# A change to a kernel

A Trainium2 kernel in raw Bass. Each change is traced through the code before it is run; then its result is given, and at the end why.

## The inputs

From the reference program:

~~~python
kernel_name = 'mk_seq_preln_d2_jaxref_r8_1abd85'
~~~

The reference program's inputs, by name, type and shape:

~~~text
L0_attn_z: float32 [2, 1024, 128]
L0_attn_wq: float32 [128, 64]
L0_attn_wk: float32 [128, 64]
L0_attn_wv: float32 [128, 64]
L0_attn_fcq_w: float32 [64, 1024]
L0_attn_fcq_b: float32 [1024]
L0_attn_fck_w: float32 [64, 1024]
L0_attn_fck_b: float32 [1024]
L0_attn_fcv_w: float32 [64, 1024]
L0_attn_fcv_b: float32 [1024]
L0_attn_fco_w: float32 [1024, 128]
L0_attn_fco_b: float32 [128]
L0_ffn_router_w: float32 [8, 128]
L0_ffn_up_proj: float32 [8, 128, 256]
L0_ffn_down_proj: float32 [8, 128, 128]
L1_attn_W_kv_down: float32 [128, 128]
L1_attn_W_k_up: float32 [128, 128]
L1_attn_W_v_up: float32 [128, 128]
L1_attn_W_q: float32 [128, 128]
L1_attn_W_q_rope: float32 [128, 32]
L1_attn_W_k_rope: float32 [128, 32]
L1_attn_W_o: float32 [128, 128]
L1_ffn_Wr1: float32 [128, 32]
L1_ffn_br1: float32 [32]
L1_ffn_Wr2: float32 [32, 8]
L1_ffn_br2: float32 [8]
L1_ffn_Ws1: float32 [128, 512]
L1_ffn_bs1: float32 [512]
L1_ffn_Ws2: float32 [512, 128]
L1_ffn_bs2: float32 [128]
L1_ffn_We1: float32 [8, 128, 512]
L1_ffn_be1: float32 [8, 512]
L1_ffn_We2: float32 [8, 512, 128]
L1_ffn_be2: float32 [8, 128]
~~~

## The kernel

This version passes the check below. Parts that the changes do not touch are left out, as marked.

~~~python
import numpy as np
from contextlib import ExitStack
import concourse.bass as bass
from concourse import mybir
F32 = mybir.dt.float32
F32R = mybir.dt.float32r
U32 = mybir.dt.uint32
ACT = mybir.ActivationFunctionType
ALU = mybir.AluOpType
AX = mybir.AxisListType
ds, ts = bass.ds, bass.ts
P = 128
E = 128
B, T = 2, 1024
N = B * T
NT = N // P
TT = T // P
BLK = 512
NBLK = N // BLK
TPB = BLK // P
# ... lines 21 to 25 left out
H1, D1, DR = 16, 8, 32
QUADS = H1 // 4
STEPS1 = B * QUADS
SCALE1 = float(D1 + DR) ** -0.5
# ... lines 30 to 36 left out
        ins = nc.vector.bn_stats(m.stats[:, t, :], m.x[:, t, :])
# ... lines 38 to 40 left out
        ins = nc.vector.bn_aggr(m.mv[:, t, :], m.stats[:, t, :])
# ... lines 42 to 52 left out
        at = TPB * j + t
        ins = nc.vector.tensor_scalar(m.xn[:, j % 2, t, :], m.x[:, at, :], m.mv[:, at, 0:1], m.rstd[:, at:at + 1],
                                      ALU.subtract, ALU.mult)
# ... lines 56 to 61 left out
        ins = nc.tensor.transpose(tr[j % 2][:, ts(t, P)], m.xn[:, j % 2, t, :], m.ident[:, :])
# ... lines 63 to 71 left out
        def sb(name, shape, dt=F32):
            return ctx.enter_context(nc.sbuf_tensor(name, shape, dt))
# ... lines 74 to 82 left out
        one = sb("one", [D0, 1])
# ... lines 84 to 96 left out
        def sem(name):
            return m.ctx.enter_context(nc.semaphore(name))
# ... lines 99 to 110 left out
        def product(a):
            return wc[:, a, 0:len(groups[a]) * (D0 + 1)].rearrange("p (h c) -> p h c", c=D0 + 1)
# ... lines 113 to 265 left out
    for kt in range(TT):
# ... lines 267 to 283 left out
RING = 3
def ring_of_pairs():
    tiles = [("UNIT", u) for u in range(len(in_psum(FIRST_UNITS)))]
# ... lines 287 to 289 left out
                tiles.append(("ST", 2 * TT * n + 2 * rest[0] + rest[1]))
            elif what == "UNIT" and rest[0] not in "rn":
                tiles.append(("UNIT", place(n, tuple(rest))))
    last = first_of(STEPS0)
    return tiles + [("UNIT", last), ("UNIT", last + 1)]
LAST_UNITS = [("l", 0), ("r", 0), ("n", 0), ("g", 0)]
def l0_attention(nc, m, d):
    with ExitStack() as ctx:
        def sb(name, shape, dt=F32):
            return ctx.enter_context(nc.sbuf_tensor(name, shape, dt))
        def sem(name):
            return m.ctx.enter_context(nc.semaphore(name))
        R2 = range(2)
        qq = [[sb(f"qq{a}{h}", [P, T], F32R) for h in R2] for a in R2]
        q2 = [[sb(f"q2_{a}{h}", [P, T], F32R) for h in R2] for a in R2]
        prob = [sb(f"prob{s}", [P, 2, T]) for s in range(4)]
        psum_k = [sb(f"psum_k{a}", [P, 2, T]) for a in R2]
        ut = sb("ut", [P, T])
# ... lines 308 to 313 left out
        mx = sb("mx", [P, 2, 2, TT])
        mmax = sb("mmax", [P, 2, TT])
        tcol = sb("tcol", [2 * TT, P])
        mrow = sb("mrow", [2 * TT, P], F32R)
        pv = ctx.enter_context(nc.psum_tensor("pv", [P, T], F32))
        pair = [ctx.enter_context(nc.psum_tensor(f"pair{i}", [P, 2, BLK], F32)) for i in range(RING)]
        tiles = ring_of_pairs()
        turn = {tile: i for i, tile in enumerate(tiles)}
        def buffer(kind, at):
            return pair[turn[(kind, at)] % RING]
        def await_buffer(pe, kind, at):
            i = turn[(kind, at)]
            if i >= RING:
                before, count = tiles[i - RING]
                pe.wait_ge(exp_done if before == "ST" else read, count + 1)
        cleared = sem("cleared")
        row_loaded, sums_moved, inv_ready = sem("row_loaded"), sem("sums_moved"), sem("inv_ready")
        filled, read = sem("work_filled"), sem("work_read")
        hi_done, mmax_ready = sem("hi_done"), sem("mmax_ready")
        st_filled, exp_done, pv_done, ut_ready = sem("st_filled"), sem("exp_done"), sem("pv_done"), sem("ut_ready")
        summed, norm_done = sem("summed"), sem("norm_done")
        block = ctx.enter_context(nc.Block())
        def batch(k):
            return T * (k // PAIRS)
# ... lines 338 to 405 left out
            def project(k, j, u):
                act.wait_ge(filled, u + 1)
                for h in R2:
                    head = 2 * (k % PAIRS) + h
                    nc.scalar.activation(qq[k % 2][h][:, ts(j, BLK)], buffer("UNIT", u)[:, h, :], ACT.Identity,
                                         bias=m.q_bias[:, head:head + 1]).then_inc(hi_done, 1)
            def keep_product(s, j):
                act.wait_ge(pv_done, 2 * TT * s + 2 * (TT - 1) + j + 1)
                if s:
                    act.wait_ge(norm_done, s)
                nc.scalar.copy(ut[:, ts(j, BLK)], pv[:, ts(j, BLK)]).then_inc(ut_ready, 1)
# ... lines 417 to 482 left out
            def run(units, base, done, ahead):
                seen = 0
                for kind, x in units:
                    unit(kind, x, base + seen, done if kind in "lrng" else ahead)
                    seen += kind not in "rn"
# ... lines 488 to 493 left out
        def _(pe):
# ... lines 495 to 529 left out
            def product(s, kt, j):
                pe.wait_ge(exp_done, 2 * TT * s + 2 * kt + j + 1)
                if kt == 0 and s:
                    pe.wait_ge(ut_ready, 2 * (s - 1) + j + 1)
                for h in R2:
                    ins = nc.tensor.matmul(pv[D0 * h:D0 * (h + 1), ts(j, BLK)], m.c_all[:, TT * (s // PAIRS) + kt, :],
                                           prob[kt % 4][:, h, ts(j, BLK)],
                                           start=(kt == 0), stop=(kt == TT - 1))
                ins.then_inc(pv_done, 1)
# ... lines 539 to 541 left out
            for n in range(STEPS0):
                for what, *rest in step_script(n):
# ... lines 544 to 550 left out
                    else:
# ... lines 552 to 557 left out
                        for h in R2:
                            buf = buffer("ST", at)[:, h, :]
# ... lines 560 to 572 left out
        def sem(name):
            return m.ctx.enter_context(nc.semaphore(name))
# ... lines 575 to 606 left out
def split_chunks(m):
    width = 9 * P
# ... lines 609 to 612 left out
        for at in range(0, size, width):
# ... lines 614 to 619 left out
def router(nc, m, d, layer, w_dram, w1_dram, b1_dram, b2_dram):
    L = str(layer)
    with ExitStack() as ctx:
        def sb(name, shape, dt=F32):
            return ctx.enter_context(nc.sbuf_tensor(name + "_r" + L, shape, dt))
        def sem(name):
            return m.ctx.enter_context(nc.semaphore(name + "_r" + L))
# ... lines 627 to 643 left out
        loaded, m.ln_step, m.std_ready = sem("loaded"), sem("ln_step"), sem("std_ready")
        xn_ready, transposed, xt_ready = sem("xn_ready"), sem("transposed"), sem("xt_ready")
        hid_filled, hid_ready, logits_done = sem("hid_filled"), sem("hid_ready"), sem("logits_done")
        step, shifted, exp_done, gate_ready = sem("step"), sem("shifted"), sem("exp_done"), sem("gate_ready")
# ... lines 648 to 682 left out
        def _(v):
            count = [0]
# ... lines 685 to 766 left out
        def _(pe):
            pe.wait_ge(loaded, 16 * n_loads)
            transpose_block(nc, pe, m, 0, tr, xn_ready, xt_ready, transposed)
            for j in range(NBLK):
# ... lines 771 to 779 left out
                src = m.xt_all if layer == 0 else hr
# ... lines 781 to 788 left out
def experts0(nc, m, d):
    with ExitStack() as ctx:
        def sb(name, shape, dt=F32):
            return ctx.enter_context(nc.sbuf_tensor(name, shape, dt))
        def pb(name, shape):
            return ctx.enter_context(nc.psum_tensor(name, shape, F32))
        def sem(name):
            return m.ctx.enter_context(nc.semaphore(name))
# ... lines 797 to 800 left out
        rest = [sb(f"hid0_rest{i}", [P, BLK], F32R) for i in range(R)]
# ... lines 802 to 814 left out
        def _(pe):
            with pe.Fori(0, NBLK) as j:
# ... lines 817 to 822 left out
                for e in range(NEXP):
                    if e >= 2:
                        pe.wait_ge(hid_done, NEXP * j + e - 1)
                    for half, h in ((0, h1), (1, h2)):
                        part = ts(half, P)
# ... lines 828 to 865 left out
        def _(v):
            with v.Fori(0, NBLK) as j:
                v.wait_ge(m.spread, 16 * (j + 1))
                for e in range(NEXP):
                    at = NEXP * j + e
# ... lines 871 to 882 left out
def l1_prologue(nc, m, d):
    with ExitStack() as ctx:
        def sb(name, shape, dt=F32):
            return ctx.enter_context(nc.sbuf_tensor(name, shape, dt))
        def pb(name, shape):
            return ctx.enter_context(nc.psum_tensor(name, shape, F32))
        def sem(name):
            return m.ctx.enter_context(nc.semaphore(name))
# ... lines 891 to 896 left out
        ca, cb, rot, low = ([sb(f"{n}{i}", [P, BLK]) for i in range(2)] for n in ("ca", "cb", "rot", "low"))
        hi = [sb(f"hi1_{i}", [P, BLK], F32R) for i in range(2)]
# ... lines 899 to 903 left out
        loaded, m.ln_step, m.std_ready = sem("loaded1"), sem("ln_step1"), sem("std_ready1")
# ... lines 905 to 908 left out
        cleared, m_ready = sem("v_cleared"), sem("m_ready")
# ... lines 910 to 919 left out
        def _(pool):
            nc.gpsimd.memset(v_rows, 0.0).then_inc(cleared, 1)
            pool.wait_ge(cleared, 1)
            nc.gpsimd.memset(v_rows[:, :, D1:D1 + 1], 1.0).then_inc(cleared, 1)
        @block.vector
        def _(v):
            layernorm_statistics(nc, v, m)
            def rotate(u):
# ... lines 928 to 932 left out
                nc.vector.tensor_tensor(cb[u % 2][:, :], rp[u % 2][1][:, :], cs[:, 1, pos], ALU.mult).then_inc(r_read, 1)
# ... lines 934 to 936 left out
            def pack(u):
                v.wait_ge(hi_ready, u + 1)
                _, dst, n = rotary[u % 2]
# ... lines 940 to 944 left out
            v.wait_ge(loaded, 16 * 8)
            v.wait_ge(cleared, 2)
            nc.vector.tensor_copy(m.identr[:, :], m.ident[:, :])
            nc.vector.tensor_copy(m.maskr[:, :, :], masks[:, :, :]).then_inc(m_ready, 1)
            for j in range(NBLK):
# ... lines 950 to 955 left out
                for t in range(TPB):
                    ins = nc.vector.tensor_copy(m.v_all[:, j // 2, :, TPB * (j % 2) + t, :, 0:D1],
                                                vp[:, t, :].rearrange("p (q g d) -> p q g d", q=QUADS, d=D1))
# ... lines 959 to 963 left out
        def _(act):
            deviation(nc, act, m)
            def copy_xt(j):
                act.wait_ge(transposed, j + 1)
                nc.scalar.copy(m.xt_all[:, ts(j, BLK)], tr[j % 2][:, :]).then_inc(xt_ready, 1)
            copy_xt(0)
            act.wait_ge(loaded, 16 * 8)
            for j in range(NBLK):
# ... lines 972 to 974 left out
                nc.scalar.copy(m.ck_all[:, ts(j, BLK)], ckp[:, :]).then_inc(ck_ready, 1)
                for u in (2 * j, 2 * j + 1):
# ... lines 977 to 980 left out
                    nc.scalar.activation(low[u % 2][:, :], rot[u % 2][:, :], ACT.Copy, scale=m.coef[:, c:c + 1])
                    nc.scalar.copy(hi[u % 2][:, :], rot[u % 2][:, :]).then_inc(hi_ready, 1)
        @block.tensor
        def _(pe):
            transpose_block(nc, pe, m, 0, tr, xn_ready, xt_ready, transposed)
            pe.wait_ge(loaded, 16 * 8)
            for j in range(NBLK):
# ... lines 988 to 992 left out
                nc.tensor.matmul(ckp[:, :], wkv[:, :], m.xt_all[:, ts(j, BLK)], start=True, stop=True
                                 ).then_inc(ck_filled, 1)
                for u in (2 * j, 2 * j + 1):
                    if u % 2:
                        pe.wait_ge(ck_ready, j + 1)
                        if j:
                            pe.wait_ge(v_read, j)
                        for t in range(TPB):
                            ins = nc.tensor.matmul(vp[:, t, :], m.ck_all[:, ts(TPB * j + t, P)], wv[:, :],
                                                   start=True, stop=True)
                        ins.then_inc(v_filled, 1)
                    if u >= 2:
                        pe.wait_ge(r_read, u - 1)
                    src, _, n = rotary[u % 2]
                    for s in range(2):
# ... lines 1008 to 1064 stand in the diff
            return ctx.enter_context(nc.sbuf_tensor(name, shape, dt))
        def sem(name):
            return m.ctx.enter_context(nc.semaphore(name))
        R2, R4 = range(2), range(4)
        HEAD = 3 * DR
# ... lines 1070 to 1367 stand in the diff
        at = [ctx.enter_context(nc.sbuf_tensor(f"at{i}", [P, BLK], F32)) for i in range(2)]
        tr = [ctx.enter_context(nc.psum_tensor(f"tr_o{i}", [P, BLK], F32)) for i in range(2)]
        out = [ctx.enter_context(nc.psum_tensor(f"out_o{i}", [P, TPB, E], F32)) for i in range(2)]
        def sem(name):
            return m.ctx.enter_context(nc.semaphore(name))
        loaded, transposed, at_ready, out_filled, added = (sem("wo_loaded"), sem("tr_o"), sem("at_ready"),
                                                           sem("out_filled"), sem("added_o"))
        block = ctx.enter_context(nc.Block())
        @block.sync
        def _(sp):
            sp.dma_start(wo[:, :], d["wo"]).then_inc(loaded, 16)
        @block.tensor
        def _(pe):
            pe.wait_ge(loaded, 16)
            for j in range(NBLK):
                if j >= 2:
                    pe.wait_ge(at_ready, j - 1)
                for t in range(TPB):
                    src = m.attn[:, TPB * j + t, :, :, :].rearrange("p a b c -> p (a b c)")
                    ins = nc.tensor.transpose(tr[j % 2][:, ts(t, P)], src, m.ident[:, :])
# ... lines 1388 to 1391 left out
                for t in range(TPB):
                    ins = nc.tensor.matmul(out[j % 2][:, t, :], at[j % 2][:, ts(t, P)], wo[:, :], start=True, stop=True)
                ins.then_inc(out_filled, 1)
        @block.scalar
        def _(act):
            for j in range(NBLK):
# ... lines 1398 to 1400 left out
                nc.scalar.copy(at[j % 2][:, :], tr[j % 2][:, :]).then_inc(at_ready, 1)
        @block.vector
        def _(v):
            for j in range(NBLK):
                v.wait_ge(out_filled, j + 1)
                xs = m.x[:, TPB * j:TPB * (j + 1), :]
                nc.vector.tensor_tensor(xs, out[j % 2][:, :, :], xs, ALU.add).then_inc(added, 1)
def experts1(nc, m, d):
    with ExitStack() as ctx:
        def sb(name, shape, dt=F32):
            return ctx.enter_context(nc.sbuf_tensor(name, shape, dt))
        def pb(name, shape):
            return ctx.enter_context(nc.psum_tensor(name, shape, F32))
        def sem(name):
            return m.ctx.enter_context(nc.semaphore(name))
# ... lines 1416 to 1419 left out
        rest = [sb(f"silu1_rest{i}", [P, BLK], F32R) for i in range(R)]
# ... lines 1421 to 1430 left out
        def rest_of(eng, engine, j, u):
            eng.wait_ge(lead_done, UNITS * j + u + 1)
# ... lines 1433 to 1506 left out
def build(nc, d):
    with ExitStack() as ctx:
        m = Mem()
        m.ctx = ctx
        def sb(name, shape, dt=F32):
            return ctx.enter_context(nc.sbuf_tensor(name, shape, dt))
        m.x = sb("x", [P, NT, E])
        m.ident = sb("ident", [P, P])
# ... lines 1515 to 1560 left out
        with ExitStack() as layer:
# ... lines 1562 to 1572 left out
            loaded = ctx.enter_context(nc.semaphore("biases1_loaded"))
# ... lines 1574 to 1581 left out
def kernel(**inputs):
# ... lines 1583 to 1610 left out
        for at, rest in ((2, row // 32 == 1), (4, row // 32 == 2),
                         (6, row % 32 // 8 == 1), (8, row % 32 // 8 == 2)):
# ... lines 1613 to 1619 left out
    wq, wk, wv = i["L0_attn_wq"], i["L0_attn_wk"], i["L0_attn_wv"]
# ... lines 1621 to 1659 left out
    ins, feed = {}, {}
# ... lines 1661 to 1663 left out
        ins[name] = nc.dram_tensor("in_" + name, a.shape, _mybir.dt.float32, kind="ExternalInput").ap()
# ... lines 1665 to 1672 left out
~~~

## The check

Each version is built for the chip and then run in the instruction-level simulator with its race detector on. The run must end, and the outputs must be finite and agree with the reference within bounds. A version can fail by a data race, a semaphore race, a deadlock, NaN or inf, wrong values, a read of memory that it has not written, or a refusal by the build. The simulator fills memory that was never written with NaN and refuses most reads of bytes that still belong to an earlier tile. The race detector takes semaphore waits and drains, with what follows from them, as order. Queue order serves between TensorE's matmuls and transposes, except in the row-tile case below; on another engine it does not order a compute instruction's write after an earlier compute instruction's read, whatever the distance. It also counts as data races, when nothing orders them, two engines on one PSUM bank and 32-partition quadrant, reads included; two matmuls from different row tiles of one tiling mode into one bank and quadrant; and two Pool instructions in which different Q7 cores both read or both write the same 16 partitions, the cores being counted from each operand's start partition. A wait on an engine's compute instruction covers its earlier compute instructions. Most reads of SBUF or PSUM bytes last written under another tensor's name are refused, padding included.

## Change 1, to the kernel above

~~~diff
--- before.py
+++ after.py
@@ -1008,57 +1008,62 @@
                         ins = nc.tensor.matmul(rp[u % 2][s][:, :], wrope[:, 2 * n + s, :], src[:, ts(j, BLK)],
                                                start=True, stop=True)
                     ins.then_inc(r_filled, 1)
-def s_pieces():
+def s_width(t):
+    return (t + 1) * P
+EARLY1 = [("e", t, pair) for t in range(TPB) for pair in range(2)]
+def late_of(pair):
+    return [("s", t, 2 * pair + h) for h in range(2) for t in range(TPB, TT)] + [("m", pair, 0)]
+def units1(k_next, k_project, k_done):
+    left = [[("k", 0, 0)] * k_project, [("q", 0, 0)] * k_project, [("t", 0, 0)] * k_done]
     out = []
-    for t in range(TT):
-        width = (t + 1) * P
-        if width <= BLK:
-            out.append((t, 0, width, True))
-        else:
-            out += [(t, 0, BLK, False), (t, BLK, width - BLK, True)]
+    for i, unit in enumerate(EARLY1 * k_next or left[2]):
+        out.append(unit)
+        if k_next and i in (1, 3, 5):
+            out += left[(i - 1) // 2]
+    if k_next:
+        out += late_of(0) + late_of(1)
     return out
-PIECES = s_pieces()
-EARLY = [u for u in range(len(PIECES)) if PIECES[u][0] < TPB]
-LATE = [u for u in range(len(PIECES)) if PIECES[u][0] >= TPB]
-def s_early(first, last):
-    return [("s", g, u) for g in range(4) for u in EARLY][first:last]
-def s_late():
-    out = [("s", g, u) for g in range(4) for u in LATE]
-    for g in range(3):
-        out.insert(len(LATE) * (g + 1) + 2 + g, ("m", g, 0))
-    return out + [("m", 3, 0)]
-PROJ1 = [("k", 0, 0), ("q", 0, 0), ("k", 0, 1), ("q", 0, 1)]
-START1 = PROJ1 + s_early(0, None) + PROJ1 + s_late()
-NEXT1 = (PROJ1[:1] + s_early(0, 2) + PROJ1[1:2] + s_early(2, 8) + PROJ1[2:3] + s_early(8, 10) + PROJ1[3:]
-         + s_early(10, None) + s_late())
-FINISH1 = [("t", 0, 0), ("t", 0, 1)]
-FULL1 = FINISH1 + NEXT1
-AT_TILE = [8, 8, 8, 8, 7, 7, 6, 5]
-def before_last_projection(units, seen):
-    same = [i for i in range(seen) if units[i][0] == units[seen][0]]
-    return same[-1] if same else None
-def quads_ahead(units, seen):
-    kind = units[seen][0]
-    return 1 + (kind in "kq" and not (units is START1 and seen < len(PROJ1)))
-def script1(units):
-    left, out = list(units), []
+START1 = [("k", 0, 0), ("q", 0, 0), ("k", 1, 0), ("q", 1, 0)] + units1(True, False, False)
+def units_of1(n):
+    return units1(n + 1 < STEPS1, n + 2 < STEPS1, n > 0)
+AT_TILE = [6, 6, 5, 5, 4, 3, 0, 0]
+def q_pieces(kt):
+    lo = P * kt
+    return [(lo, BLK), (BLK, T)] if lo < BLK else [(lo, T)]
+def script1(n):
+    left, out = units_of1(n), []
     for kt in range(TT):
         parts = [("ST", kt, g) for g in range(4)]
         if kt:
-            parts += [("PV", kt - 1, n) for n in range(len(q_pieces(kt - 1)))]
-        for n, part in enumerate(parts):
+            parts += [("PV", kt - 1, x) for x in range(len(q_pieces(kt - 1)))]
+        elif n:
+            parts.append(("PV", -1, 0))
+        for x, part in enumerate(parts):
             out.append(part)
-            for _ in range(AT_TILE[kt] * (n + 1) // len(parts) - AT_TILE[kt] * n // len(parts)):
+            for _ in range(AT_TILE[kt] * (x + 1) // len(parts) - AT_TILE[kt] * x // len(parts)):
                 if left:
                     out.append(("UNIT",) + left.pop(0))
-    out.append(("PV", TT - 1, 0))
     return out + [("UNIT",) + u for u in left]
-def units_before1(n):
-    at_0 = len(START1)
-    return at_0 if isinstance(n, int) and n == 0 else at_0 + len(NEXT1) + len(FULL1) * (n - 1)
-def q_pieces(kt):
-    lo = P * kt
-    return [(lo, BLK), (BLK, T)] if lo < BLK else [(lo, T)]
+def first_of1(n):
+    return len(START1) + sum(len(units_of1(s)) for s in range(n))
+def place1(n, unit):
+    if n < 0:
+        return START1.index(unit)
+    return first_of1(n) + units_of1(n).index(unit)
+def ring_of_pairs1():
+    tiles = [("UNIT", u) for u in range(len(START1))]
+    for n in range(STEPS1):
+        for what, *rest in script1(n):
+            if what == "ST":
+                tiles.append(("ST", 4 * (TT * n + rest[0]) + rest[1]))
+            elif what == "UNIT":
+                tiles.append(("UNIT", place1(n, tuple(rest))))
+    return tiles + [("UNIT", first_of1(STEPS1))]
+def projected_by(k, kind):
+    return place1(-1, (kind, k, 0)) if k < 2 else place1(k - 2, (kind, 0, 0))
+ROPE_FILLS = [k for k in range(STEPS1) if k % QUADS < 2]
+def rope_fills(k):
+    return len([f for f in ROPE_FILLS if f <= k])
 def l1_attention(nc, m, d):
     with ExitStack() as ctx:
         def sb(name, shape, dt=F32):
@@ -1070,298 +1075,271 @@
         ROW = HEAD + 3 * D1
         kk = [sb(f"l1_kk{a}", [P, 4, T], F32R) for a in R2]
         qq = [sb(f"l1_qq{a}", [P, 4, T], F32R) for a in R2]
-        wk, wq = sb("l1_wk", [P, P]), sb("l1_wq", [P, P])
-        val = [sb(f"l1_v{a}", [P, TT, 4, 32]) for a in R2]
         prob = [sb(f"l1_prob{s}", [P, 4, T]) for s in R2]
         low = [sb(f"l1_low{i}", [P, BLK]) for i in R2]
         hi = [sb(f"l1_hi{i}", [P, BLK], F32R) for i in R2]
         head = [sb(f"l1_head{s}", [P, T], F32R) for s in R2]
         ut = sb("l1_ut", [P, T])
-        mx = sb("l1_mx", [P, 4, TT, 2])
-        mmax = sb("l1_mmax", [P, 4, TT])
-        negm = sb("l1_negm", [P, 4, TT])
-        mrow = [sb(f"l1_mrow{g}", [TT, P], F32R) for g in R4]
-        rs = sb("l1_rs", [P, 2, TPB, 4])
-        st = [ctx.enter_context(nc.psum_tensor(f"l1_st{h}", [P, T], F32)) for h in R2]
+        mx = sb("l1_mx", [P, 4, TT])
+        mrow = [sb(f"l1_mrow{pair}", [2 * TT, P], F32R) for pair in R2]
+        rs = sb("l1_rs", [P, TT, 4])
         pv = ctx.enter_context(nc.psum_tensor("l1_pv", [P, T], F32))
-        work = [ctx.enter_context(nc.psum_tensor(f"l1_work{h}", [P, BLK], F32)) for h in R2]
-        start_work = work + [st[h][:, ts(j, BLK)] for h in R2 for j in R2]
-        cleared = sem("cleared1")
-        w_loaded = sem("l1_w_loaded")
-        val_loaded, rope_copied = [sem(f"val_loaded{a}") for a in R2], sem("rope_copied")
-        rope_loaded, k_loaded, q_loaded = ([[sem(f"{name}_loaded{a}{j}") for j in R2] for a in R2]
-                                           for name in ("rope", "k", "q"))
-        row_loaded = [sem(f"row_loaded1{g}") for g in R4]
-        filled, read, halves = sem("work_filled1"), sem("work_read1"), sem("halves")
-        negm_ready, mmax_ready, rs_ready = sem("negm_ready1"), sem("mmax_ready1"), sem("rs_ready")
+        pair = [ctx.enter_context(nc.psum_tensor(f"l1_pair{i}", [P, T], F32)) for i in range(RING)]
+        tiles = ring_of_pairs1()
+        turn = {tile: i for i, tile in enumerate(tiles)}
+        project_units = {projected_by(k, kind): 4 * k + 2 * (kind == "q") + 2 for k in range(STEPS1) for kind in "kq"}
+        evict_units = [u for u in range(first_of1(STEPS1) + 1) if u not in project_units]
+        read_count = {u: i + 1 for i, u in enumerate(evict_units)}
+        cleared, rope_copied, pv_cleared = sem("cleared1"), sem("rope_copied"), sem("pv_cleared1")
+        rope_loaded, heads_loaded = ([sem(f"{name}_loaded1{j}") for j in R2] for name in ("rope", "heads"))
+        row_loaded = [sem(f"row_loaded1{x}") for x in R2]
+        filled, read, halves, headed = sem("work_filled1"), sem("work_read1"), sem("halves"), sem("headed")
+        rs_ready = sem("rs_ready")
         st_filled, exp_done, pv_done, ut_ready = sem("st_filled1"), sem("exp_done1"), sem("pv_done1"), sem("ut_ready1")
         block = ctx.enter_context(nc.Block())
-        def steps(eng, step):
-            step(0, 0, True, False)
-            with eng.Fori(0, (STEPS1 - 2) // 2) as i:
-                step(2 * i + 1, 1, False, False)
-                step(2 * i + 2, 0, False, False)
-            step(STEPS1 - 1, 1, False, True)
-        def units_of(first, last):
-            return NEXT1 if first else FINISH1 if last else FULL1
-        def at_unit(first, last, kind, j):
-            return [u[0] == kind and u[2] == j for u in units_of(first, last)].index(True)
-        def even_of(first, par):
-            return (len(START1) + (0 if first else len(NEXT1) + (1 + par) * len(FULL1))) % 2
+        def batch(k):
+            return T * (k // QUADS)
+        def buffer(kind, at):
+            return pair[turn[(kind, at)] % RING]
+        def await_buffer(pe, kind, at):
+            i = turn[(kind, at)]
+            if i >= RING:
+                before, count = tiles[i - RING]
+                if before == "ST":
+                    pe.wait_ge(exp_done, count + 1)
+                elif count in project_units:
+                    pe.wait_ge(halves, project_units[count])
+                else:
+                    pe.wait_ge(read, read_count[count])
         @block.sync
         def _(sp):
-            v_steps = m.v_all[:, :, :, :, :, :].rearrange("p b q t g d -> p (b q t g) d")
-            def load_weights(k):
-                sp.dma_start(wk[:, :], m.wk_all[:, k % QUADS, :]).then_inc(w_loaded, 16)
-                sp.dma_start(wq[:, :], m.wq_all[:, k % QUADS, :]).then_inc(w_loaded, 16)
-            def load_values(k, par):
-                sp.dma_start(val[par][:, :, :, 0:2 * D1].rearrange("p t g d -> p (t g) d"),
-                             v_steps[:, ds(TT * 4 * k, TT * 4), :]
-                             ).then_inc(val_loaded[par], 16)
-            def load_rows(k, par, j):
-                load_heads(par, j)
-                load_rope(k, par, j)
-            def load_heads(par, j):
+            def load_heads(k, j):
                 half = ts(j, BLK)
-                for dst, src, loaded in ((kk, head[0], k_loaded), (qq, head[1], q_loaded)):
+                if k:
+                    sp.wait_ge(heads_loaded[j], 128 * k)
+                sp.wait_ge(headed, 4 * k + 2 + j + 1)
+                for dst, src in ((kk, head[0]), (qq, head[1])):
                     for h in R4:
-                        sp.dma_start(dst[par][HEAD:P, h, half].bitcast(F32),
-                                     src[32 * h:32 * (h + 1), half].bitcast(F32)).then_inc(loaded[par][j], 16)
-            def load_rope(k, par, j):
-                sp.dma_start(qq[par][0:HEAD, :, ts(j, BLK)].bitcast(F32),
-                             m.qr[0:HEAD, ds(T * (k // QUADS % B) + BLK * j, BLK)].unsqueeze(1)
-                             .to_broadcast([HEAD, 4, BLK]).bitcast(F32)).then_inc(rope_loaded[par][j], 16)
-            def max_rows(par, units, base):
-                seen = 0
-                for kind, g, j in units:
-                    if kind == "m":
-                        sp.wait_ge(read, base + seen + 1)
-                        sp.dma_start(qq[par][ROW:ROW + 1, g, :].bitcast(F32), mrow[g][:, :].bitcast(F32)
-                                     ).then_inc(row_loaded[g], 16)
-                    seen += 1
-            load_weights(0)
-            load_rope(0, 0, 0)
-            load_rope(0, 0, 1)
-            sp.wait_ge(read, len(PROJ1) // 2)
-            load_heads(0, 0)
-            sp.wait_ge(read, len(PROJ1))
-            load_heads(0, 1)
-            load_weights(1)
-            sp.wait_ge(read, START1.index(("m", 0, 0)) - len(LATE) - 2)
-            load_weights(2)
-            load_rows(1, 1, 0)
-            sp.wait_ge(cleared, 2)
-            load_values(0, 0)
-            max_rows(0, START1, 0)
-            def step(n, par, first, last):
-                if not last:
-                    base, units = units_before1(n), units_of(first, last)
-                    if not first:
-                        sp.wait_ge(pv_done, TT * n)
-                    load_rows(n + 1, 1 - par, 1)
-                    load_values(n + 1, 1 - par)
-                    sp.wait_ge(read, base + units.index(("q", 0, 1)) + 1)
+                        sp.dma_start(dst[k % 2][HEAD:P, h, half].bitcast(F32),
+                                     src[32 * h:32 * (h + 1), half].bitcast(F32)).then_inc(heads_loaded[j], 16)
+            def load_rope(k, j):
+                sp.dma_start(qq[k % 2][0:HEAD, :, ts(j, BLK)].bitcast(F32),
+                             m.qr[0:HEAD, ds(batch(k) + BLK * j, BLK)].unsqueeze(1)
+                             .to_broadcast([HEAD, 4, BLK]).bitcast(F32)).then_inc(rope_loaded[j], 16)
+            def max_rows(k, x):
+                sp.wait_ge(read, read_count[place1(k - 1, ("m", x, 0))])
+                sp.dma_start(qq[k % 2][ROW:ROW + 1, 2 * x:2 * x + 2, :].bitcast(F32), mrow[x][:, :].bitcast(F32)
+                             ).then_inc(row_loaded[x], 16)
+            for k in R2:
+                for j in R2:
+                    load_rope(k, j)
+                    sp.wait_ge(rope_loaded[j], 16 * (k + 1))
+            for k in R2:
+                for j in R2:
+                    load_heads(k, j)
+            for x in R2:
+                max_rows(0, x)
+            for n in range(STEPS1):
+                if n + 2 < STEPS1:
                     sp.wait_ge(st_filled, 4 * (TT * n + TPB))
-                    load_rows(n + 2, par, 0)
-                    load_weights(n + 3)
-                    max_rows(1 - par, units, base)
-            steps(sp, step)
-            sp.wait_ge(w_loaded, 32 * (STEPS1 + 2))
-            sp.wait_ge(rope_loaded[0][0], 16 * (STEPS1 // 2 + 1))
-            sp.wait_ge(k_loaded[0][0], 64 * (STEPS1 // 2 + 1))
-            sp.wait_ge(q_loaded[0][0], 64 * (STEPS1 // 2 + 1))
+                    if n + 2 in ROPE_FILLS:
+                        load_rope(n + 2, 0)
+                    load_heads(n + 2, 0)
+                if n + 1 < STEPS1:
+                    for x in R2:
+                        max_rows(n + 1, x)
+                if n + 2 < STEPS1:
+                    sp.wait_ge(st_filled, 4 * TT * (n + 1))
+                    if n + 2 in ROPE_FILLS:
+                        load_rope(n + 2, 1)
+                    load_heads(n + 2, 1)
+            for j in R2:
+                sp.wait_ge(rope_loaded[j], 16 * len(ROPE_FILLS))
+                sp.wait_ge(heads_loaded[j], 128 * STEPS1)
+            for x in R2:
+                sp.wait_ge(row_loaded[x], 16 * STEPS1)
         @block.scalar
         def _(act):
-            def run(n, par, todo, base, even, first, units, work=work):
-                seen = 0
-                for what, kind, *rest in todo:
-                    if what == "UNIT":
-                        j = rest[1]
-                        if kind in "kq":
-                            act.wait_ge(filled, base + seen + 1)
-                            back = before_last_projection(units, seen)
-                            if back is not None:
-                                act.wait_ge(read, base + back + 1)
-                            elif not (isinstance(base, int) and base == 0):
-                                act.wait_ge(read, base)
-                            b = kind == "q"
-                            buf = work[(even + seen) % len(work)]
-                            c = 6 + 2 * (kind == "q")
-                            one = m.coef[:, 10:11] if kind == "k" else m.coef[:, 11:12]
-                            nc.scalar.activation(low[b][:, :], buf[:, :], ACT.Identity, scale=m.coef[:, c:c + 1], bias=one)
-                            nc.scalar.copy(hi[b][:, :], buf[:, :]).then_inc(halves, 1)
-                        seen += 1
-                    elif what == "ST":
-                        kt, g = kind, rest[0]
-                        act.wait_ge(st_filled, 4 * (TT * n + kt) + g + 1)
-                        if not (first and kt < 2):
-                            act.wait_ge(pv_done, TT * n + kt - 1)
-                        nc.scalar.activation(prob[kt % 2][:, g, P * kt:T], st[g % 2][:, P * kt:T], ACT.Exp,
-                                             scale=SCALE1).then_inc(exp_done, 1)
+            def project(k, kind, u):
+                act.wait_ge(filled, u + 1)
+                c = 6 + 2 * (kind == "q")
+                one = m.coef[:, 10:11] if kind == "k" else m.coef[:, 11:12]
+                for j in R2:
+                    v = 4 * k + 2 * (kind == "q") + j
+                    if v >= 2:
+                        act.wait_ge(headed, v - 1)
+                    src = buffer("UNIT", u)[:, ts(j, BLK)]
+                    nc.scalar.activation(low[v % 2][:, :], src, ACT.Identity, scale=m.coef[:, c:c + 1], bias=one)
+                    nc.scalar.copy(hi[v % 2][:, :], src).then_inc(halves, 1)
+            def keep_product(k):
+                act.wait_ge(pv_done, TT * (k + 1))
+                if k:
+                    act.wait_ge(read, read_count[place1(k, ("t", 0, 0))])
+                nc.scalar.copy(ut[:, :], pv[:, :]).then_inc(ut_ready, 1)
             for g in R4:
                 nc.scalar.copy(kk[0][0:HEAD, g, 0:BLK], m.kr[0:HEAD, 0:BLK].bitcast(F32)).then_inc(rope_copied, 1)
-            run(-1, 1, [("UNIT",) + u for u in START1], 0, 0, True, START1, start_work)
-            def step(n, par, first, last):
-                units = units_of(first, last)
-                run(n, par, script1(units), units_before1(n), even_of(first, par), first, units)
-                act.wait_ge(pv_done, TT * (n + 1))
-                if not first:
-                    act.wait_ge(read, units_before1(n) + at_unit(first, last, "t", 1) + 1)
-                nc.scalar.copy(ut[:, :], pv[:, :]).then_inc(ut_ready, 1)
-            steps(act, step)
+            for u, (kind, x, _) in enumerate(START1):
+                if kind in "kq":
+                    project(x, kind, u)
+            for n in range(STEPS1):
+                for what, *rest in script1(n):
+                    if what == "UNIT":
+                        if rest[0] in "kq":
+                            project(n + 2, rest[0], place1(n, tuple(rest)))
+                    elif what == "PV":
+                        if rest[0] < 0:
+                            keep_product(n - 1)
+                    else:
+                        kt, g = rest
+                        at = 4 * (TT * n + kt) + g
+                        act.wait_ge(st_filled, at + 1)
+                        if TT * n + kt >= 2:
+                            act.wait_ge(pv_done, TT * n + kt - 1)
+                        nc.scalar.activation(prob[kt % 2][:, g, P * kt:T], buffer("ST", at)[:, P * kt:T], ACT.Exp,
+                                             scale=SCALE1).then_inc(exp_done, 1)
+            keep_product(STEPS1 - 1)
         @block.gpsimd
         def _(pool):
-            nc.gpsimd.memset(mx[:, :, :, :], -3e38).then_inc(cleared, 1)
+            def copy_rope(k, j):
+                for g in R4:
+                    nc.gpsimd.tensor_copy(kk[k % 2][0:HEAD, g, ts(j, BLK)],
+                                          m.kr[0:HEAD, ds(batch(k) + BLK * j, BLK)].bitcast(F32)
+                                          ).then_inc(rope_copied, 1)
             pool.wait_ge(rope_copied, 4)
-            def copy_rope(k, par, j):
-                for g in R4:
-                    nc.gpsimd.tensor_copy(kk[par][0:HEAD, g, ts(j, BLK)],
-                                          m.kr[0:HEAD, ds(T * (k // QUADS % B) + BLK * j, BLK)].bitcast(F32)
-                                          ).then_inc(rope_copied, 1)
-            copy_rope(0, 0, 1)
-            for a in R2:
-                ins = nc.gpsimd.memset(val[a][:, :, :, 2 * D1:], 0.0)
-            ins.then_inc(cleared, 1)
-            copy_rope(1, 1, 0)
-            def step(n, par, first, last):
-                if not last:
-                    if not first:
-                        pool.wait_ge(st_filled, 4 * TT * n)
-                    copy_rope(n + 1, 1 - par, 1)
+            copy_rope(0, 1)
+            copy_rope(1, 0)
+            copy_rope(1, 1)
+            for n in range(STEPS1):
+                if n + 2 in ROPE_FILLS:
                     pool.wait_ge(st_filled, 4 * (TT * n + TPB))
-                    copy_rope(n + 2, par, 0)
-            steps(pool, step)
+                    copy_rope(n + 2, 0)
+                    pool.wait_ge(st_filled, 4 * TT * (n + 1))
+                    copy_rope(n + 2, 1)
         @block.vector
         def _(v):
-            def combine(g, k, u_last):
-                v.wait_ge(read, u_last + 1)
-                nc.vector.tensor_tensor(mmax[:, g, :], mx[:, g, :, 0], mx[:, g, :, 1], ALU.max).then_inc(mmax_ready, 1)
-                v.wait_ge(mmax_ready, 4 * k + g + 1)
-                nc.vector.tensor_scalar(negm[:, g, :], mmax[:, g, :], -1.0, None, ALU.mult).then_inc(negm_ready, 1)
-            def run(n, par, units, base, even, work=work):
-                seen = 0
-                for kind, g, j in units:
-                    u, buf = base + seen, work[(even + seen) % len(work)]
-                    if kind in "kq":
-                        k = n + quads_ahead(units, seen)
-                        c, b = 6 + 2 * (kind == "q"), kind == "q"
-                        v.wait_ge(halves, 4 * k + 2 * j + (kind == "q") + 1)
-                        if not (isinstance(k, int) and k == 0):
-                            loaded = (k_loaded if kind == "k" else q_loaded)[1 - par]
-                            v.wait_ge(loaded[j], 64 * ((k - 1) // 2 + 1))
-                        nc.vector.scalar_tensor_tensor(head[kind == "q"][:, ts(j, BLK)], hi[b][:, :].bitcast(F32),
-                                                       m.coef[:, c + 1:c + 2], low[b][:, :], ALU.mult, ALU.add
-                                                       ).then_inc(read, 1)
-                    elif kind == "s":
-                        t, key, width, diagonal = PIECES[j]
-                        v.wait_ge(filled, u + 1)
-                        nc.vector.reduce_max(mx[:, g, t, (key > 0):(key > 0) + 1], buf[:, 0:width], AX.X
-                                             ).then_inc(read, 1)
-                        if j == len(PIECES) - 1:
-                            combine(g, n + 1, u)
-                    elif kind == "m":
-                        k = n + 1
-                        if not (isinstance(k, int) and k == 0):
-                            v.wait_ge(row_loaded[g], 16 * k)
-                        v.wait_ge(filled, u + 1)
-                        nc.vector.tensor_copy(mrow[g][:, :], buf[0:TT, 0:P]).then_inc(read, 1)
-                    else:
-                        k = n - 1
-                        v.wait_ge(filled, u + 1)
-                        parts = buf[:, :].rearrange("p (t g c) -> p t g c", t=TPB, g=4)
-                        nc.vector.reciprocal(rs[:, j, :, :], parts[:, :, :, D1]).then_inc(rs_ready, 1)
-                        v.wait_ge(rs_ready, 2 * k + j + 1)
-                        nc.vector.tensor_tensor(m.attn[:, ds(TT * (k // QUADS) + TPB * j, TPB), k % QUADS, :, :],
-                                                parts[:, :, :, 0:D1],
-                                                rs[:, j, :, :].unsqueeze(3).to_broadcast([P, TPB, 4, D1]),
-                                                ALU.mult).then_inc(read, 1)
-                    seen += 1
-            v.wait_ge(cleared, 1)
-            run(-1, 1, START1, 0, 0, start_work)
-            def step(n, par, first, last):
-                run(n, par, units_of(first, last), units_before1(n), even_of(first, par))
-            steps(v, step)
-            run(STEPS1, 0, FINISH1, units_before1(STEPS1 - 1) + 2, even_of(False, 1))
+            def put_head(k, kind):
+                c = 6 + 2 * (kind == "q")
+                for j in R2:
+                    at = 4 * k + 2 * (kind == "q") + j
+                    v.wait_ge(halves, at + 1)
+                    if k:
+                        v.wait_ge(heads_loaded[j], 128 * k)
+                    nc.vector.scalar_tensor_tensor(head[kind == "q"][:, ts(j, BLK)], hi[at % 2][:, :].bitcast(F32),
+                                                   m.coef[:, c + 1:c + 2], low[at % 2][:, :], ALU.mult, ALU.add
+                                                   ).then_inc(headed, 1)
+            def unit(kind, a, b, u, n):
+                if kind in "kq":
+                    put_head(a if n < 0 else n + 2, kind)
+                    return
+                buf = buffer("UNIT", u)
+                v.wait_ge(filled, u + 1)
+                if kind == "e":
+                    nc.vector.reduce_max(mx[:, 2 * b:2 * b + 2, a],
+                                         buf[:, :].rearrange("p (h n) -> p h n", h=2)[:, :, 0:s_width(a)], AX.X
+                                         ).then_inc(read, 1)
+                elif kind == "s":
+                    nc.vector.reduce_max(mx[:, b, a:a + 1], buf[:, 0:s_width(a)], AX.X).then_inc(read, 1)
+                elif kind == "m":
+                    if n + 1:
+                        v.wait_ge(row_loaded[a], 16 * (n + 1))
+                    nc.vector.tensor_scalar(mrow[a][:, :], buf[0:2 * TT, 0:P], -1.0, None, ALU.mult).then_inc(read, 1)
+                else:
+                    k = n - 1
+                    parts = buf[:, :].rearrange("p (t g c) -> p t g c", t=TT, g=4)
+                    nc.vector.reciprocal(rs[:, :, :], parts[:, :, :, D1]).then_inc(rs_ready, 1)
+                    v.wait_ge(rs_ready, k + 1)
+                    nc.vector.tensor_tensor(m.attn[:, ds(TT * (k // QUADS), TT), k % QUADS, :, :], parts[:, :, :, 0:D1],
+                                            rs[:, :, :].unsqueeze(3).to_broadcast([P, TT, 4, D1]),
+                                            ALU.mult).then_inc(read, 1)
+            nc.vector.memset(pv[:, :], 0.0).then_inc(pv_cleared, 1)
+            for u, (kind, a, b) in enumerate(START1):
+                unit(kind, a, b, u, -1)
+            for n in range(STEPS1):
+                for kind, a, b in units_of1(n):
+                    unit(kind, a, b, place1(n, (kind, a, b)), n)
+            unit("t", 0, 0, first_of1(STEPS1), STEPS1)
         @block.tensor
         def _(pe):
-            def unit(kind, g, j, u, buf, par, k, turns):
-                if not (isinstance(u, int) and u < turns):
-                    pe.wait_ge(read, u - turns + 1)
+            def score(out, k, g, t, width):
+                nc.tensor.matmul(out[:, 0:min(width, BLK)], qq[k % 2][:, g, ts(t, P)],
+                                 kk[k % 2][:, g, 0:min(width, BLK)], start=True, stop=(width > BLK))
+                if width > BLK:
+                    nc.tensor.matmul(out[:, BLK:width], qq[k % 2][:, g, ts(t, P)], kk[k % 2][:, g, BLK:width],
+                                     start=True, stop=False)
+                return nc.tensor.matmul(out[:, width - P:width], m.identr[:, :], m.maskr[:, 0, :], start=False, stop=True)
+            def unit(kind, a, b, u, n):
+                buf = buffer("UNIT", u)
+                await_buffer(pe, "UNIT", u)
                 if kind in "kq":
-                    w, src = (wk, m.ck_all) if kind == "k" else (wq, m.xt_all)
-                    if kind == "k" and j == 0:
-                        pe.wait_ge(w_loaded, 32 * (k + 1))
-                    ins = nc.tensor.matmul(buf[:, :], w[:, :], src[:, ds(T * (k // QUADS % B) + BLK * j, BLK)],
-                                           start=True, stop=True)
+                    k = a if n < 0 else n + 2
+                    w, src = (m.wk_all, m.ck_all) if kind == "k" else (m.wq_all, m.xt_all)
+                    for j in R2:
+                        ins = nc.tensor.matmul(buf[:, ts(j, BLK)], w[:, k % QUADS, :], src[:, ds(batch(k) + BLK * j, BLK)],
+                                               start=True, stop=True)
+                elif kind == "e":
+                    k = n + 1
+                    if a == 0 and b == 0:
+                        pe.wait_ge(rope_loaded[0], 16 * rope_fills(k))
+                        pe.wait_ge(rope_copied, 8 * rope_fills(k) - 4)
+                        pe.wait_ge(heads_loaded[0], 128 * (k + 1))
+                    for h in R2:
+                        ins = score(buf[:, ts(h, BLK)], k, 2 * b + h, a, s_width(a))
                 elif kind == "s":
-                    half = PIECES[j][0] >= TPB
-                    if j in (EARLY[0], LATE[0]):
-                        pe.wait_ge(rope_copied, 8 * k + 4 * half + g + 1)
-                        if g == 0:
-                            pe.wait_ge(rope_loaded[par][half], 16 * (k // 2 + 1))
-                            pe.wait_ge(k_loaded[par][half], 64 * (k // 2 + 1))
-                            pe.wait_ge(q_loaded[par][half], 64 * (k // 2 + 1))
-                    t, key, width, diagonal = PIECES[j]
-                    ins = nc.tensor.matmul(buf[:, 0:width], qq[par][:, g, ts(t, P)], kk[par][:, g, key:key + width],
-                                           start=True, stop=not diagonal)
-                    if diagonal:
-                        ins = nc.tensor.matmul(buf[:, width - P:width], m.identr[:, :], m.maskr[:, 0, :],
-                                               start=False, stop=True)
+                    k = n + 1
+                    if a == TPB and b == 0:
+                        pe.wait_ge(rope_loaded[1], 16 * rope_fills(k))
+                        pe.wait_ge(rope_copied, 8 * rope_fills(k))
+                        pe.wait_ge(heads_loaded[1], 128 * (k + 1))
+                    ins = score(buf, k, b, a, s_width(a))
                 elif kind == "m":
-                    pe.wait_ge(negm_ready, 4 * k + g + 1)
-                    ins = nc.tensor.matmul(buf[0:TT, 0:P], negm[:, g, :], m.ident[:, :], start=True, stop=True)
+                    pe.wait_ge(read, read_count[place1(n, ("s", TT - 1, 2 * a + 1))])
+                    ins = nc.tensor.matmul(buf[0:2 * TT, 0:P], mx[:, 2 * a:2 * a + 2, :].rearrange("p h t -> p (h t)"),
+                                           m.ident[:, :], start=True, stop=True)
                 else:
-                    pe.wait_ge(ut_ready, k + 1)
-                    for t in range(TPB):
-                        ins = nc.tensor.transpose(buf[:, ts(t, P)], ut[:, ts(TPB * j + t, P)], m.ident[:, :])
+                    pe.wait_ge(ut_ready, n)
+                    for t in range(TT):
+                        ins = nc.tensor.transpose(buf[:, ts(t, P)], ut[:, ts(t, P)], m.ident[:, :])
                 ins.then_inc(filled, 1)
-            def run(n, par, todo, base, even, first, units, work=work):
-                seen = 0
-                for what, *rest in todo:
+            def product(k, kt, piece):
+                if piece == 0:
+                    pe.wait_ge(exp_done, 4 * (TT * k + kt + 1))
+                    if kt == 0:
+                        if k:
+                            pe.wait_ge(ut_ready, k)
+                        else:
+                            pe.wait_ge(pv_cleared, 1)
+                lo, hi_ = q_pieces(kt)[piece]
+                for g in R4:
+                    ins = nc.tensor.matmul(pv[32 * g:32 * g + 2 * D1, lo:hi_],
+                                           m.v_all[:, k // QUADS, k % QUADS, kt, g, :], prob[kt % 2][:, g, lo:hi_],
+                                           start=(kt == 0), stop=(kt == TT - 1 or (kt == 3 and lo < BLK)))
+                if piece == len(q_pieces(kt)) - 1:
+                    ins.then_inc(pv_done, 1)
+            for u, (kind, a, b) in enumerate(START1):
+                unit(kind, a, b, u, -1)
+            for n in range(STEPS1):
+                for what, *rest in script1(n):
                     if what == "UNIT":
-                        kind, g, j = rest
-                        k = n - 1 if kind == "t" else n + quads_ahead(units, seen)
-                        unit(kind, g, j, base + seen, work[(even + seen) % len(work)], 1 - par, k, len(work))
-                        seen += 1
-                    elif what == "ST":
+                        unit(*rest, place1(n, tuple(rest)), n)
+                    elif what == "PV":
+                        kt, piece = rest
+                        product(n if kt >= 0 else n - 1, kt % TT, piece)
+                    else:
                         kt, g = rest
                         at = 4 * (TT * n + kt) + g
-                        if not (first and kt == 0 and g < 2):
-                            pe.wait_ge(exp_done, at - 1)
-                        if kt == 0:
-                            pe.wait_ge(row_loaded[g], 16 * (n + 1))
-                        buf = st[g % 2]
-                        pieces = q_pieces(kt)
-                        for n_piece, (lo, hi_) in enumerate(pieces):
-                            ins = nc.tensor.matmul(buf[:, lo:hi_], kk[par][:, g, ts(kt, P)], qq[par][:, g, lo:hi_],
-                                                   start=True, stop=(n_piece > 0))
-                            if n_piece == 0:
+                        if kt == 0 and g % 2 == 0:
+                            pe.wait_ge(row_loaded[g // 2], 16 * (n + 1))
+                        await_buffer(pe, "ST", at)
+                        buf = buffer("ST", at)
+                        for x, (lo, hi_) in enumerate(q_pieces(kt)):
+                            ins = nc.tensor.matmul(buf[:, lo:hi_], kk[n % 2][:, g, ts(kt, P)], qq[n % 2][:, g, lo:hi_],
+                                                   start=True, stop=(x > 0))
+                            if x == 0:
                                 ins = nc.tensor.matmul(buf[:, lo:lo + P], m.identr[:, :], m.maskr[:, 1, :],
                                                        start=False, stop=True)
                         ins.then_inc(st_filled, 1)
-                    else:
-                        kt, piece = rest
-                        if piece == 0:
-                            pe.wait_ge(exp_done, 4 * (TT * n + kt + 1))
-                        if kt == 0 and piece == 0:
-                            pe.wait_ge(val_loaded[par], 16 * (n // 2 + 1))
-                            if not first:
-                                pe.wait_ge(ut_ready, n)
-                        lo, hi_ = q_pieces(kt)[piece]
-                        for g in R4:
-                            ins = nc.tensor.matmul(pv[32 * g:32 * (g + 1), lo:hi_], val[par][:, kt, g, :],
-                                                   prob[kt % 2][:, g, lo:hi_], start=(kt == 0),
-                                                   stop=(kt == TT - 1 or (kt == 3 and lo < BLK)))
-                        if piece == len(q_pieces(kt)) - 1:
-                            ins.then_inc(pv_done, 1)
-            run(-1, 1, [("UNIT",) + u for u in START1], 0, 0, True, START1, start_work)
-            pe.wait_ge(read, len(START1))
-            def step(n, par, first, last):
-                units = units_of(first, last)
-                run(n, par, script1(units), units_before1(n), even_of(first, par), first, units)
-            steps(pe, step)
-            run(STEPS1, 0, [("UNIT",) + u for u in FINISH1], units_before1(STEPS1 - 1) + 2, even_of(False, 1), False,
-                FINISH1)
+            product(STEPS1 - 1, TT - 1, 0)
+            unit("t", 0, 0, first_of1(STEPS1), STEPS1)
 def l1_output(nc, m, d):
     with ExitStack() as ctx:
         wo = ctx.enter_context(nc.sbuf_tensor("wo", [P, E], F32))
~~~

### Trace

1. Hunk by hunk.
 - Script functions: units become ("e"), ("s"), ("m"), ("k"), ("q"), ("t") with two-bank buffers; `script1(n)` moves each step's last product to ("PV", -1, 0) in the next step; `AT_TILE` and `ring_of_pairs1` are new.
 - Allocation: `val`, `wk`, `wq`, `st`, `work`, `mmax`, `negm` go; `pair[0..2]`, a smaller `mx` and `mrow[2]` come; the semaphores `headed` and `pv_cleared` are new.
 - sync: head, rope and max-row loads, unrolled.
 - scalar: `project`, `keep_product`, the exps.
 - gpsimd: rope copies only.
 - vector: `put_head`, `unit`, the memset of `pv`.
 - tensor: `score`, `unit`, `product`, the main loop.

2. PSUM space. `pv` is 1024 fp32, so 4 KiB, two banks. Three `pair` tensors of the same size make six. The total is eight banks of 2 KiB, which fits exactly. SBUF loses tensors, so no sum is needed.

3. Who writes all of `pv` before `nc.scalar.copy(ut[:, :], pv[:, :])`? Products write `pv[32 * g:32 * g + 2 * D1]`, 16 partitions of each 32. The other 16 come from `nc.vector.memset(pv[:, :], 0.0)`, and the PE waits `pv_cleared` 1 before the first product. Every partition has been written under its own name, so the read is covered. The memset is fp32, legal for VectorE into PSUM.

4. Heads ring. `project` numbers halves v = 4k + 2(q) + j. START1 begins k0, q0, k1, q1, giving v = 0..7 in order on both ScalarE and VectorE. Reuse of `hi[v % 2]` waits `headed` v - 1, which counts the read of half v - 2. `put_head` for k = 1 waits `heads_loaded[j]` 128; one load is eight DMAs of 16, so 128. `load_heads` waits `headed` 4k + 2 + j + 1, which is the q half j. These agree.

5. Is `kk`/`qq` overwritten too early? `load_heads(n + 2, 0)` comes after `st_filled` 4(8n + 4), when ST tiles kt 0..3 of step n have read columns 0..511 of both. Half 1 comes after 4·8(n + 1). Score units for step n ran in step n - 1, earlier on the PE. Rope loads use the same gates. No early overwrite appears.

6. `mx` and the max rows. The m unit waits `read_count` of ("s", 7, 2a + 1), after the e units and the earlier s units on VectorE. `mx[:, 2a:2a+2, :]` gives 16 columns, so `buf[0:16, 0:128]`, which matches `mrow` [16, 128] and a row of 2·1024. The count 16(n + 1) on `row_loaded` matches one DMA per step.

7. Ring of pairs. `ring_of_pairs1` walks START1, then `script1(n)`, in the PE's own order, so tile i waits on tile i - 3. Projections release by `halves` 4k + 2(q) + 2, the others by `read_count`, the ST tiles by `exp_done` count + 1. START1 has 4 + 8 + 18 = 30 units. The index lookups are unique.

8. Probabilities. ScalarE waits `pv_done` 8n + kt - 1 before writing `prob[kt % 2]`. At kt = 1 of step n that is 8n, which includes the deferred product kt = 7 of step n - 1. Its reader of `prob[1]` is therefore finished.

9. The deferred product against the t unit: can t come before the product that feeds it? The t unit on the PE does `pe.wait_ge(ut_ready, n)`. `ut_ready` rises only in `keep_product(k)`, which does `act.wait_ge(pv_done, TT * (k + 1))`; ScalarE runs `keep_product(n - 1)` at ("PV", -1, 0) of step n. The PE therefore has to issue PV -1 before t.

10. First trips. Step 0 has `k_done` false, so no t, and PV -1 is absent too. Step 1 has units e e k e e q e e t e e, then the late ones, so t is index 8. `AT_TILE[0]` is 6, so kt = 0 takes indices 0..5, and t falls in kt = 1, after PV -1. Step 6 has n + 2 = 8, no projections, so the list is e ×6, t, e e: index 6, still the first unit of kt = 1, after PV -1. These steps close.

11. Last trip, n = 7, since STEPS1 = 2·4 = 8. `units1(False, False, True)`: `EARLY1 * k_next` is an empty list, so `or left[2]` gives [("t", 0, 0)], the only unit. In `script1(7)` kt = 0 has parts ST0, ST1, ST2, ST3, PV -1, five in all. After x = 0 the loop takes 6·1 // 5 - 0 = 1 unit. So the order is ST(0, 0), t, ST(0, 1), ST(0, 2), ST(0, 3), PV -1.

12. Follow the counts. On reaching t the PE waits `ut_ready` 7. By the end of step 6 `pv_done` has 6·8 for steps 0..5 plus kt 0..6 of step 6, which is 55. ScalarE has run `keep_product(0..5)`, so `ut_ready` is 6. `keep_product(6)` needs `pv_done` 56, given by `product(6, 7, 0)` at PV -1 of step 7, behind t in the same PE stream. ScalarE stops even sooner: its exp for ST(0, 1) of step 7 waits `st_filled`, whose matmul is also behind t. Can any other increment lift `ut_ready`? No other line increments it. The PE waits on ScalarE, and ScalarE on the PE.

13. Anything met before step 7? The score matmuls write `out[:, 0:512]` and `out[:, 512:width]`, one bank each. Products use column positions 32g in one bank; the Trainium skill (PSUM page) says different column tiles with disjoint partitions may share a bank. The final waits on SP come after the stall. The rope counts 16·`rope_fills(k)` give 16, 32, 32, 32, 48, 64, 64, 64, matching the loads. No earlier fault shows in the printed lines.

14. Weighing: the cycle at the first t of step 7 is fixed by program order and holds on every schedule. No race or wrong value shows before it. The forecast is a hang in the last step.

Verdict before the run: it deadlocks (chance of passing: 4 in 100).

### Result

The version deadlocked.

~~~text
DeadlockException: Deadlock detected!
simulate(): machine quiescent with 31 timeline(s) still parked — deadlock:
  core 0 I-11618: parked on SemWait { wait: SyncWait { sync_type: semaphore, id: 204, ant_name: Some("ut_ready1"), wait_mode: sem_ge_imm, wait_value: Some(7), wait_reg: None }, receive_overhead_ns: 29 }
  core 0 I-11819: parked on SemWait { wait: SyncWait { sync_type: semaphore, id: 97, ant_name: Some("barrier_Pool_Activation_PE_DVE_SP_release"), wait_mode: sem_ge_imm, wait_value: Some(1), wait_reg: None }, receive_overhead_ns: 0 }
  core 0 I-11821: parked on SemWait { wait: SyncWait { sync_type: semaphore, id: 96, ant_name: Some("barrier_Pool_Activation_PE_DVE_SP_gather"), wait_mode: sem_ge_imm, wait_value: Some(4), wait_reg: None }, receive_overhead_ns: 8 }
[cut]
~~~

## Trying a fix

Steps 11 and 12 found this fault. The parked wait on `ut_ready1` for 7 is the PE's `pe.wait_ge(ut_ready, n)` for the only unit of step 7, which `script1` places ahead of ("PV", -1, 0). The barrier waits follow from it; the message is cut after three timelines.

~~~diff
--- before.py
+++ after.py
@@ -1042,5 +1042,5 @@
             out.append(part)
             for _ in range(AT_TILE[kt] * (x + 1) // len(parts) - AT_TILE[kt] * x // len(parts)):
-                if left:
+                if left and (kt or left[0][0] != "t"):
                     out.append(("UNIT",) + left.pop(0))
     return out + [("UNIT",) + u for u in left]
~~~

In step 7 the t unit now follows ST(1, 0), after `product(6, 7, 0)` brings `pv_done` to 56, so `keep_product(6)` can raise `ut_ready` to 7. Other steps keep their scripts. The ring follows `script1`: t waits for ST(0, 2), and ST(1, 3) waits for t. No count or space changes. The remaining risk is a race or wrong value in the last step or the later stages, which the hang hid. Chance of passing: 89 in 100.

The patched version passed the check.

The run confirms that the cycle is gone and that no other check fires; the patched version was not run on a chip. The patch cures the fault: the PE now issues ("PV", -1, 0) ahead of the "t" unit. It adds no wait and gives up nothing that the change could have had, since "t" needs that product's result. No second place needs mending: the last "t" follows `product(STEPS1 - 1, TT - 1, 0)`.

## Why change 1 failed

The rule comes from the code: each engine takes its stream in order, and a wait there cannot be met by an increment that depends on a later instruction of the same stream.

Before the change, `script1` appended ("PV", TT - 1, 0) to its own step's script, and "t" came with the next step's units or in `FINISH1`. The producer was therefore always ahead of its consumer. A chip would hang as well, because the semaphore waits are real.

The trace in hindsight. The forecast was right. Step 12 decided it, on the placement that step 11 worked out, and the message shows the wait for 7. One line of step 13 is false, without bearing on the verdict: SP's final waits do not come after the stall. The last loads they count, `max_rows(7, x)`, wait only on the "m" units of step 6, so SP can pass them. Step 1 also calls `AT_TILE` new; the name stood in the code before, and the change gives it new values, which does not touch the verdict either. The counts of step 10 hold on recount: "t" at index 8 in step 1 and 6 in step 6, both past the six units of kt = 0; so do the 30 units in START1 of step 7. The result also settles that nothing stopped the run before that wait, as step 13 expected. The pass of the patched version agrees with steps 2 to 8 on the checker's side only.

To carry over. When a product is deferred into the next step's script and units are spread by a per-tile budget, see that in every step the consumer's wait comes after the producer in the same engine's stream. Check the last step too, because its shortened unit list can bring the consumer ahead.
